# Tail of a GNN + MoE FFN kernel: regrouping of the closing layernorm tiles, and new semaphores and engines for the last chunk's scatter-adds

A Trainium2 kernel in raw Bass, reviewed for correctness before it was run.

## The reference

~~~python
import numpy as np
import jax
import jax.numpy as jnp
def _softmax(x, axis=-1):
    return jax.nn.softmax(x, axis=axis)
def _gelu(x):
    return jax.nn.gelu(x, approximate=True)
def _silu(x):
    return jax.nn.silu(x)
def _sigmoid(x):
    return jax.nn.sigmoid(x)
def _layernorm(x, axis=-1, eps=1e-05):
    m = jnp.mean(x, axis=axis, keepdims=True)
    v = jnp.var(x, axis=axis, keepdims=True)
    return (x - m) / jnp.sqrt(v + eps)
def _scatter_add(tgt, idx, src, axis=0):
    return tgt.at[idx].add(src)
def _segment_sum(src, seg, n):
    return jax.ops.segment_sum(src, seg, n)
kernel_name = 'mk_gnn_ffn_d1_gnn_r8_03ea4a'
def setup_inputs(seed: int=0):
    np.random.seed(seed)
    _w = jnp.asarray
    def _rec_inputs():
        import jax
        import jax.numpy as jnp
        _gk = jax.random.key(seed)
        x = -0.0003019 + 1 * jax.random.normal(jax.random.fold_in(_gk, 1), (1250, 1024), jnp.float32)
        src = jax.random.randint(jax.random.fold_in(_gk, 2), (20000,), 0, 1250, jnp.int32)
        dst = jax.random.randint(jax.random.fold_in(_gk, 3), (20000,), 0, 1250, jnp.int32)
        _o = jnp.argsort(dst, stable=True)
        src = src[_o]
        dst = dst[_o]
        return (x, src, dst)
    x, src, dst = _rec_inputs()
    def _L0_gnn_setup():
        import jax, jax.numpy as jnp
        import numpy as np
        N = 2500
        E = 40000
        D_IN = 1024
        D_OUT = 1024
        key = jax.random.key(seed)
        k1, k2, k3, k4 = jax.random.split(key, 4)
        x = jax.random.normal(k1, (N, D_IN), dtype=jnp.float32)
        edge_index = jax.random.randint(k2, (2, E), 0, N, dtype=jnp.int64)
        W = jax.random.normal(k3, (D_OUT, D_IN), dtype=jnp.float32) * (1.0 / np.sqrt(D_IN))
        b = jax.random.normal(k4, (D_OUT,), dtype=jnp.float32) * 0.01
        return {'x': x, 'edge_index': edge_index, 'W': W, 'b': b}
    _L0_gnn_all = _L0_gnn_setup()
    _L0_gnn_in = {k: v for k, v in _L0_gnn_all.items() if k in ('W', 'b')}
    del _L0_gnn_all
    def _L0_ffn_setup():
        import jax, jax.numpy as jnp
        import numpy as np
        B, S, H = (8, 1024, 1024)
        FF = 512
        E = 8
        TOP_K = 2
        LN_EPS = 1e-12
        def _layernorm(x, w, b):
            mu = jnp.mean(x, axis=-1, keepdims=True)
            var = jnp.mean(jnp.square(x - mu), axis=-1, keepdims=True)
            return (x - mu) * jax.lax.rsqrt(var + LN_EPS) * w + b
        key = jax.random.key(seed)
        ks = jax.random.split(key, 8)
        sc_h = 1.0 / np.sqrt(H)
        sc_ff = 1.0 / np.sqrt(FF)
        return {'hidden_states': jax.random.normal(ks[0], (B, S, H), jnp.float32), 'router_w': jax.random.normal(ks[1], (E, H), jnp.float32) * sc_h, 'router_b': jnp.zeros((E,), jnp.float32), 'w1': jax.random.normal(ks[2], (E, FF, H), jnp.float32) * sc_h, 'b1': jax.random.normal(ks[3], (E, FF), jnp.float32) * 0.01, 'w2': jax.random.normal(ks[4], (E, H, FF), jnp.float32) * sc_ff, 'b2': jax.random.normal(ks[5], (E, H), jnp.float32) * 0.01, 'ln_w': jnp.ones((H,), jnp.float32), 'ln_b': jnp.zeros((H,), jnp.float32)}
    _L0_ffn_all = _L0_ffn_setup()
    _L0_ffn_in = {k: v for k, v in _L0_ffn_all.items() if k in ('router_w', 'router_b', 'w1', 'b1', 'w2', 'b2', 'ln_w', 'ln_b')}
    del _L0_ffn_all
    return {'x': x, 'src': src, 'dst': dst, 'L0_gnn_W': _L0_gnn_in['W'], 'L0_gnn_b': _L0_gnn_in['b'], 'L0_ffn_router_w': _L0_ffn_in['router_w'], 'L0_ffn_router_b': _L0_ffn_in['router_b'], 'L0_ffn_w1': _L0_ffn_in['w1'], 'L0_ffn_b1': _L0_ffn_in['b1'], 'L0_ffn_w2': _L0_ffn_in['w2'], 'L0_ffn_b2': _L0_ffn_in['b2'], 'L0_ffn_ln_w': _L0_ffn_in['ln_w'], 'L0_ffn_ln_b': _L0_ffn_in['ln_b']}
def reference(x, src, dst, L0_gnn_W, L0_gnn_b, L0_ffn_router_w, L0_ffn_router_b, L0_ffn_w1, L0_ffn_b1, L0_ffn_w2, L0_ffn_b2, L0_ffn_ln_w, L0_ffn_ln_b):
    import jax
    import jax.numpy as jnp
    def _L0_gnn_ref(x, edge_index, W, b):
        import jax, jax.numpy as jnp
        import numpy as np
        N = 2500
        E = 40000
        D_IN = 1024
        D_OUT = 1024
        num_nodes = x.shape[0]
        self_idx = jnp.arange(num_nodes, dtype=edge_index.dtype)
        ei = jnp.concatenate([edge_index, jnp.stack([self_idx, self_idx], axis=0)], axis=1)
        row, col = (ei[0], ei[1])
        h = jnp.einsum('nd,od->no', x, W) + b
        deg = jnp.zeros((num_nodes,), dtype=h.dtype).at[row].add(1.0)
        deg_inv_sqrt = deg ** (-0.5)
        norm = deg_inv_sqrt[row] * deg_inv_sqrt[col]
        msg = norm[:, None] * h[col]
        out = jax.ops.segment_sum(msg, row, num_segments=num_nodes)
        return out
    def _L0_ffn_ref(hidden_states, router_w, router_b, w1, b1, w2, b2, ln_w, ln_b):
        import jax, jax.numpy as jnp
        import numpy as np
        B, S, H = (8, 1024, 1024)
        FF = 512
        E = 8
        TOP_K = 2
        LN_EPS = 1e-12
        def _layernorm(x, w, b):
            mu = jnp.mean(x, axis=-1, keepdims=True)
            var = jnp.mean(jnp.square(x - mu), axis=-1, keepdims=True)
            return (x - mu) * jax.lax.rsqrt(var + LN_EPS) * w + b
        b, s, h = hidden_states.shape
        flat = hidden_states.reshape(-1, h)
        logits = flat @ router_w.T + router_b
        topk_vals, topk_idx = jax.lax.top_k(logits, TOP_K)
        topk_w = jax.nn.softmax(topk_vals, axis=-1)
        out = jnp.zeros_like(flat)
        n_exp = w1.shape[0]
        for e in range(n_exp):
            cw = jnp.sum(jnp.where(topk_idx == e, topk_w, 0.0), axis=-1)
            y = jax.nn.gelu(flat @ w1[e].T + b1[e], approximate=False)
            y = y @ w2[e].T + b2[e]
            out = out + y * cw[:, None]
        out = out.reshape(b, s, h) + hidden_states
        return _layernorm(out, ln_w, ln_b)
    edge_index = jnp.stack([src, dst])
    x = x + _L0_gnn_ref(_layernorm(x, axis=-1), edge_index, L0_gnn_W, L0_gnn_b)
    x = x + _L0_ffn_ref(_layernorm(x, axis=-1)[None], L0_ffn_router_w, L0_ffn_router_b, L0_ffn_w1, L0_ffn_b1, L0_ffn_w2, L0_ffn_b2, L0_ffn_ln_w, L0_ffn_ln_b)[0]
    return x
_drawn_inputs = setup_inputs
def setup_inputs(seed=0):
    import zlib
    import numpy as np
    out = dict(_drawn_inputs(seed))
    spreads = {'L0_ffn_router_b': (0.0, 0.1), 'L0_ffn_ln_w': (1.0, 0.2), 'L0_ffn_ln_b': (0.0, 0.1)}
    factors = {'L0_gnn_b': 2.852, 'L0_ffn_b1': 24.252, 'L0_ffn_b2': 8.0}
    for name, (base, spread) in spreads.items():
        noise = np.random.default_rng([zlib.crc32(name.encode()), seed]).standard_normal(out[name].shape)
        drawn = base * np.exp(spread * noise) if base else spread * noise
        out[name] = jnp.asarray(drawn.astype(out[name].dtype))
    for name, factor in factors.items():
        out[name] = (out[name] * factor).astype(out[name].dtype)
    return out
~~~

## The kernel before

This version passed the check below.

Parts that the change does not touch are left out, as marked.

~~~python
from contextlib import ExitStack
import concourse.bass as bass
from concourse import mybir
from concourse.alu_op_type import AluOpType as ALU
F32 = mybir.dt.float32
F16 = mybir.dt.float16
F8 = mybir.dt.float8e4
I32 = mybir.dt.int32
U32 = mybir.dt.uint32
ACT = mybir.ActivationFunctionType
AXX = mybir.AxisListType.X
ds = bass.ds
P = 128
N = 1250
NT = -(-N // P)
NP = NT * P
D = 1024
DK = D // P
HALF = 512
E = 20000
EP = P
ET = -(-E // EP)
BIG = 1000.0
NE = 8
FF = 512
FK = FF // P
PIECES = 8
STAGES = 4
NW = 4 * NT
WD = P // 4
WK = NT * WD
MAIN = 5
RING = 16
EXTRA = 2
ETP = ET + MAIN + EXTRA
NSTEP = -(-(ET - MAIN) // EXTRA)
SPLIT = 4096
WORD = 20
NWORD = NW // WORD
OHW = P + WK
COUNT_GROUPS = (0, 1, 2, 3), (4, 5, 6, 7), (8, 9)
NG = len(COUNT_GROUPS)
PART_1, PART_2 = (0, 1), (2,)
STEP_BLOCKS = (0, 1), (2, 3), (4,), (5,), (6,), (7,), (8,), (9,)
NORM_GROUPS = (0,), (1,), (2, 3, 4, 5), (6, 7, 8, 9)
QUARTERS = 4
AGAIN = 4
WSCALE = 256.0
EPS1 = 1e-5
EPS2 = 1e-12
CT = 3
CH = CT * P
CPE = -(-N // CH)
CAP = CPE * CH
NROW = NP + CH
MAXC = NE + 2 * N // CH + 2
EXACT16 = 2048
RANGE_CONSTS, PE_CONSTS, EDGE_CONSTS, ALL_CONSTS = 4, 7, 8, 15
LAST_GROUPS = (0, 1, 2, 3), (4, 5, 6, 7), (8, 9)
ACT_TILES = (0, 1), (4, 5), (8,)
ADDED = LAST_GROUPS[0]
WHOLE = LAST_GROUPS[1] + LAST_GROUPS[2]
BASE = 336
CPT = CAP // P
BIG_STEPS = (EXACT16 // EP - 1 - MAIN) // EXTRA + 1
assert NWORD * WORD == NW and (MAIN + (BIG_STEPS - 1) * EXTRA) * EP < EXACT16
assert CPE & (CPE - 1) == 0
FIRST = 0, 1
FIRST_CH = len(FIRST) * P
FIRST_TILES = 7
PLAN = 32
EARLY = 4
W2AT = DK * FF
WB = 2 * PIECES * D
LO = PIECES * D
class Steps:
    def __init__(self, eng, sem):
        self.eng, self.sem, self.base, self.k = eng, sem, 0, 0
    def enter(self, base):
        self.base, self.k = base, 0
    def did(self, ins):
        self.k += 1
        ins.then_inc(self.sem, 1)
# ... lines 84 to 88 left out
def build(nc, x, src, dst, dst_rows, wst, b, router_w, router_b, b1, b2, ln_w, ln_b,
          x2_rows, cw_rows, acc_rows, slot_table, out):
    ctx = ExitStack()
    with ctx:
        def sb(name, shape, dt):
            return ctx.enter_context(nc.sbuf_tensor(name, shape, dt))
        def sem(name):
            return ctx.enter_context(nc.semaphore(name))
# ... lines 97 to 111 left out
        assert at + NP // 2 <= CT * D
        ident = sb("ident", [P, P], F32)
        ident16 = sb("ident16", [P, P], F16)
        ones16 = sb("ones16", [P, P], F16)
# ... lines 116 to 250 left out
        b2_row = [wbuf1[:, 2 * PIECES * D + i * 2 * D:2 * PIECES * D + (i + 1) * 2 * D].bitcast(F32) for i in range(2)]
        fin = [wbuf0[:, r * 2 * D:(r + 1) * 2 * D].bitcast(F32) if r < PIECES
               else stage[:, (r - PIECES) * D:(r - PIECES + 1) * D] for r in range(NT)]
        stats5 = oh_all[:, 0:NT * 12].rearrange("p (r s) -> p r s", s=12)
        mv5 = cw2[:, 0:2 * NT].rearrange("p (r s) -> p r s", s=2)
        sum5, minus5, square5 = [cw[:, i * NT:(i + 1) * NT] for i in range(3)]
        var5, std5, rstd5, q5 = [cw2[:, (2 + i) * NT:(3 + i) * NT] for i in range(4)]
        e_hi = [w[:, 0:PIECES * D] for w in (wbuf0, wbuf1)]
        e_lo = [w[:, PIECES * D:2 * PIECES * D] for w in (wbuf0, wbuf1)]
# ... lines 260 to 262 left out
        XT_AT = 2 * (NT - 2) * D
# ... lines 264 to 269 left out
        ps = ctx.enter_context(nc.psum_tensor("ps", [P, 8 * HALF], F32))
# ... lines 271 to 309 left out
        dis_done = sem("dis_done")
        down_done = sem("down_done")
        down_read = sem("down_read")
        dst_rows_in = sem("dst_rows_in")
        dve_step = sem("dve_step")
        dve_step3 = sem("dve_step3")
        dve_step4 = sem("dve_step4")
        dve_step5 = sem("dve_step5")
        e_lo_done = sem("e_lo_done")
        edges_in = sem("edges_in")
        finished = sem("finished")
        first_done = sem("first_done")
        first_hi_done = sem("first_hi_done")
        first_lo_done = sem("first_lo_done")
        gap_done = sem("gap_done")
        gap_exp = sem("gap_exp")
        gelu_done = sem("gelu_done")
        hs_hi_done = sem("hs_hi_done")
        hs_lo_done = sem("hs_lo_done")
        ids_in = sem("ids_in")
        last_adds = sem("last_adds")
        lin_done = sem("lin_done")
        lin_read = sem("lin_read")
        lnb_in = sem("lnb_in")
        mask_done = sem("mask_done")
        needs_done = sem("needs_done")
        onehot_done = sem("onehot_done")
        onehot_used = sem("onehot_used")
        out_added = sem("out_added")
        out_no_done = sem("out_no_done")
        out_stored = sem("out_stored")
        plans_done = sem("plans_done")
        pool_step4 = sem("pool_step4")
        raw_done = sem("raw_done")
        raw_read = sem("raw_read")
        ranges2_done = sem("ranges2_done")
        ranges_done = sem("ranges_done")
        rank_done = sem("rank_done")
        router_done = sem("router_done")
        rows_added = sem("rows_added")
        rstd5_done = sem("rstd5_done")
        rw_hi_done = sem("rw_hi_done")
        rw_lo_done = sem("rw_lo_done")
        scaled = sem("scaled")
        scattered = sem("scattered")
        scattered_first = sem("scattered_first")
# ... lines 356 to 371 left out
        w_scaled = sem("w_scaled")
        weighed = sem("weighed")
        x0_in = sem("x0_in")
        x1_in = sem("x1_in")
        x1b_done = sem("x1b_done")
        x2_first_stored = sem("x2_first_stored")
        x2_stored = sem("x2_stored")
# ... lines 379 to 397 left out
        gathered = [sem(f"gathered{i}") for i in range(CT)]
        added = [sem(f"added{i}") for i in range(CT)]
        extra_done = sem("extra_done")
        extra_used = sem("extra_used")
# ... lines 402 to 404 left out
        def settle(eng):
            eng.sem_inc(carrier, 1)
        def stored(eng, r):
            eng.wait_ge(x2_first_stored, 16 * min(r, FIRST_TILES))
# ... lines 409 to 419 left out
        def _(pool):
# ... lines 421 to 466 left out
            def add_lnb(r):
                rs = slice(r * D, (r + 1) * D)
                pool.wait_ge(xn_done, NT + r + 1)
                g.tensor_tensor(t[:, rs], t[:, rs], b_row[:], ALU.add).then_inc(x1b_done, 1)
            def gather_first(i, ids, tiles):
                g.indirect_dma_start(out=gx0[i], out_offset=None, in_=x2_rows[0:CH + tiles * P, :],
                                     in_offset=bass.IndirectOffsetOnAxis(ap=ids[:, i:i + 1].bitcast(U32), axis=0)
# ... lines 474 to 476 left out
            for r in range(NT + 2):
                if r < NT - 1:
                    xs_lo(NT + r)
                if 2 <= r:
# ... lines 481 to 487 left out
                    for n in range(2):
                        c = 2 * (r - 2) + n
                        g.indirect_dma_start(out=slot_table, out_offset=bass.IndirectOffsetOnAxis(
                            ap=slots[:, c:c + 1].bitcast(U32), axis=0), in_=token_no[:, r - 2:r - 1],
                            in_offset=None).then_inc(scattered_first if r - 2 < FIRST_TILES else scattered, 16)
                if 2 <= r < NT:
                    split_lo(PIECES + r - 2, e_hi[0], e_lo[0])
# ... lines 495 to 519 left out
            def chunk(c, ahead=None, last=False):
                if isinstance(c, int):
# ... lines 522 to 529 left out
                    chunk_ids(0, ids_out)
                else:
                    st4.enter(3 * c if last else 3 * c + 1)
                    for i in range(CT):
                        pool.wait_ge(added[i], 16 * c)
                    pool.sem_inc(rows_added, 1)
                    if last:
                        pool.sem_inc(last_adds, 1)
                    chunk_ids(c, ids_out)
                if ahead is not None:
                    for i in range(CT):
                        pool.wait_ge(gathered[i], 16 * c + 32)
                    pool.wait_ge(x4_done, DK * c + DK)
                    settle(pool)
                    chunk_ids(c + 2, ids)
                    gather(ahead)
                for i in range(CT):
                    pool.wait_ge(y_ready, CT * c + (i + 1))
                    settle(pool)
                    g.indirect_dma_start(out=acc_rows, out_offset=bass.IndirectOffsetOnAxis(
                        ap=ids_out[:, i:i + 1].bitcast(U32), axis=0), in_=y_out[i], in_offset=None,
                        compute_op=ALU.add).then_inc(added[i], 16)
                    if last and i:
                        pool.wait_ge(added[i - 1], 16 * c + 16)
                        pool.sem_inc(last_adds, 1)
                if not last:
                    pool.wait_ge(cw_copied, c + 1)
                    settle(pool)
                    chunk_ids(c + 1, ids_weights)
                    gather_weights(ids_weights)
                else:
                    pool.wait_ge(added[CT - 1], 16 * c + 16)
                    pool.sem_inc(last_adds, 1)
            last_1 = pool.value_load(lasts_i[0:1, 1:2], min_val=NE - 2, max_val=MAXC - 4)
            last_2 = pool.value_load(lasts_i[0:1, 2:3], min_val=NE - 3, max_val=MAXC - 5)
            chunk(0, gx0)
            with pool.Fori(0, last_2 // 2) as pair:
                chunk(pair * 2 + 1, gx)
                chunk(pair * 2 + 2, gx0)
            with pool.If(last_2 % 2):
                chunk(last_2, gx)
            chunk(last_1)
            chunk(c_last, last=True)
            g.iota(out_no, [[P, NT]], base=0, channel_multiplier=1).then_inc(out_no_done, 1)
            pool.wait_ge(out_no_done, 1)
            pool.wait_ge(out_stored, 16 * len(ADDED))
            for r in ADDED:
                pool.wait_ge(scaled, r + 1)
                g.indirect_dma_start(out=out, out_offset=bass.IndirectOffsetOnAxis(
                    ap=out_no[:, r:r + 1].bitcast(U32), axis=0), in_=fin[r], in_offset=None,
                    compute_op=ALU.add).then_inc(out_added, 16)
            pool.wait_ge(out_added, 16 * len(ADDED))
        @block.sync
        def _(sp):
# ... lines 584 to 623 left out
            for r in range(NT):
# ... lines 625 to 627 left out
                sp.wait_ge(xs_done, NT + r + 1)
                sp.dma_start(x2_rows[rows, :], xs.bitcast(F32)).then_inc(x2_first_stored if r < FIRST_TILES else x2_stored, 16)
                if r == FIRST_TILES + 1:
                    sp.wait_ge(scattered_first, 16 * 2 * FIRST_TILES)
                    sp.dma_start(ids_first[:], slot_table_v[:, 0, 0:len(FIRST)]).then_inc(ids_in, 16)
                if 2 <= r:
                    piece(PIECES + STAGES + r - 2, True)
            sp.wait_ge(cw_done, 1)
            sp.dma_start(cw_rows[CH:, :].rearrange("(r p) e -> p r e", p=P),
                         cw[:].rearrange("p (r e) -> p r e", e=NE)).then_inc(cw_stored, 16)
            sp.wait_ge(scattered, 16 * 2 * (NT - FIRST_TILES))
            sp.dma_start(ids[:], slot_table_v[:, 0, 0:CT]).then_inc(ids_in, 16)
            sp.dma_start(slot_ids_v, slot_table_v).then_inc(table_loaded, 16)
            pieces = wst.rearrange("i q p d -> (i q) p d")
            with sp.Fori(PIECES // STAGES * 2 + 1, (NE + 1) * PIECES // STAGES) as u:
                for s in range(STAGES):
                    sp.wait_ge(e_lo_done, u * STAGES + (s - STAGES + 1 - 2 * PIECES))
                    sp.dma_start(stage[:, s * D:(s + 1) * D], pieces[ds(u * STAGES + s, 1)].rearrange("o p d -> (o p) d")
                                 ).then_inc(stage_in[s], 16)
            sp.wait_ge(x1b_done, NT)
            for r in ADDED:
                sp.dma_start(out[r * P:(r + 1) * P, :], t[:, r * D:(r + 1) * D]).then_inc(out_stored, 16)
            sp.wait_ge(e_lo_done, (NE - 1) * PIECES)
            sp.wait_ge(needs_done, 1)
            for r in range(NT):
                sp.wait_ge(last_adds, sp.value_load(needs[0:1, r:r + 1], min_val=1, max_val=CT + 1))
                settle(sp)
                sp.dma_start(fin[r], acc_rows[CH + r * P:CH + (r + 1) * P, :]).then_inc(fin_in[r], 16)
            for n, r in enumerate(WHOLE):
                sp.wait_ge(finished, n + 1)
                sp.dma_start(out[r * P:(r + 1) * P, :], fin[r]).then_inc(out_stored, 16)
            sp.wait_ge(out_stored, 16 * NT)
        @block.scalar
        def _(act):
            a = nc.scalar
            scaled_of = Steps(act, w_scaled)
            def split_hi(q, hi):
                s, j = q % STAGES, q % PIECES
                piece = stage[:, s * D:(s + 1) * D]
                act.wait_ge(stage_in[s], (q // STAGES) * 16 + 16)
                scaled_of.link(a.activation(piece, piece, ACT.Copy, scale=WSCALE))
                a.activation(hi[:, j * D:(j + 1) * D], piece, ACT.Copy).then_inc(w_hi_done, 1)
            def sqrt_var(r):
                act.wait_ge(var_done, len(NORM_GROUPS) + r + 1)
                a.activation(std[:, 1:2], std[:, 0:1], ACT.Sqrt).then_inc(std_done, 1)
            def weight_hi(q):
                act.wait_ge(stage_in[q % STAGES], (q // STAGES) * 16 + 16)
                a.activation(w_hi[:, q * D:(q + 1) * D], stage[:, q % STAGES * D:(q % STAGES + 1) * D], ACT.Copy,
                             scale=WSCALE).then_inc(w_hi_done, 1)
            def norm_std(n):
                cs = slice(NORM_GROUPS[n][0], NORM_GROUPS[n][-1] + 1)
                act.wait_ge(var_done, n + 1)
                a.activation(std5[:, cs], var5[:, cs], ACT.Sqrt).then_inc(std_done, 1)
            def xs_hi(m):
                act.wait_ge(xn_done, m + 1)
                if m:
                    act.wait_ge(xt_done, m)
                a.activation(xs[:, 0:D], xn, ACT.Copy).then_inc(xs_hi_done, 1)
            def raw_out(w):
                m, j = w // 4, w % 4
# ... lines 688 to 691 left out
                with act.If(big):
                    if m >= 2:
                        act.wait_ge(raw_lo_done, m - 1)
                    a.activation(raw32, strip, ACT.Copy).then_inc(raw32_done, 1)
                a.activation(hi, strip, ACT.Copy).then_inc(raw_read, 1)
            def count_hi(m, groups):
                for g in groups:
                    his = COUNT_GROUPS[g]
                    q, at = NG * m + g, m * NP + his[0] * P
                    act.wait_ge(count_done, q + 1)
                    a.activation(ct_hi[:, at:at + len(his) * P], count_ps[q % 2][:, 0:len(his) * P], ACT.Copy
                                 ).then_inc(count_hi_read, 1)
            def xt_hi(m):
                act.wait_ge(xt_done, m + 1)
                a.activation(xt[:, m % 2 * 2 * D:m % 2 * 2 * D + D], xt_ps, ACT.Copy).then_inc(xt_hi_done, 1)
            def h_out(m, lin_ps=lin_ps):
                act.wait_ge(lin_done, m + 1)
                a.activation(t[:, m * D:(m + 1) * D], lin_ps, ACT.Copy, scale=1.0 / WSCALE).then_inc(lin_read, 1)
            act.wait_ge(consts_done, RANGE_CONSTS + 1)
            a.activation(hold[:, 1:2], span[:, 7:8], ACT.Sqrt)
            act.wait_ge(b_in, 16)
            a.activation(bias2[0:1, :], bias_row, ACT.Copy, scale=WSCALE).then_inc(bias_hi_done, 1)
            weight_hi(0)
            norm_std(0)
# ... lines 716 to 761 left out
            act.wait_ge(deg_summed, 1)
            a.activation(deg_s[:], deg_f[:], ACT.Sqrt).then_inc(deg_sqrt, 1)
            act.wait_ge(spare_in, 1 + 16 * 3 * CT)
            act.wait_ge(dis_done, 1)
            def hs_hi(m):
                a.activation(hs[:, ds(m * 2 * D, D)], t[:, ds(m * D, D)], ACT.Copy,
                             scale=dis[:, ds(m, 1)]).then_inc(hs_hi_done, 1)
            act.wait_ge(lin_read, NT - 1)
            for m in range(NT - 1):
# ... lines 771 to 774 left out
            act.wait_ge(consts_in, 16 * 5)
            a.activation(rw_hi[:], rw[:], ACT.Copy, scale=WSCALE).then_inc(rw_hi_done, 1)
            for r in range(NT + 1):
                if r >= 1:
                    act.wait_ge(x2t_done, r)
                    act.wait_ge(router_done, r - 1)
                    a.activation(x2t[:, 0:D], x2t_ps, ACT.Copy).then_inc(x2t_hi_done, 1)
                if r < NT:
                    sqrt_var(r)
                    act.wait_ge(xn_done, NT + r + 1)
                    act.wait_ge(x2t_done, r)
                    stored(act, r)
                    a.activation(xs[:, 0:D], xn, ACT.Copy).then_inc(xs_hi_done, 1)
                if 2 <= r < NT:
                    split_hi(PIECES + r - 2, e_hi[0])
# ... lines 790 to 801 left out
            def turned(c, j, at=0):
                act.wait_ge(x4_done, c * DK + (j + 1))
                a.activation(x4[:, j * 2 * CH + at:(2 * j + 1) * CH], x4_ps[j % 2][:, at:], ACT.Copy
                             ).then_inc(x4_hi_done, 1)
            def piece_hi(e, j, split):
                s = j % STAGES
                act.wait_ge(stage_in[s], (e + 2) * (16 * PIECES // STAGES) + 16 * (j // STAGES + 1))
                a.activation(split[:, j * D:(j + 1) * D], stage[:, s * D:(s + 1) * D], ACT.Copy,
                             scale=WSCALE).then_inc(w_hi_done, 1)
            for j in range(2, DK):
                first_turned(j)
# ... lines 813 to 817 left out
            for j in range(DK):
                turned(0, j, FIRST_CH)
            def chunk(c, e, split, first=False, last=False):
                if split is not None and not first:
                    for j in range(EARLY):
                        piece_hi(e, j, split)
                for f in range(FK):
                    act.wait_ge(up_done, c * FK + (f + 1))
                    settle(act)
                    a.activation(y32[:, f * CH:(f + 1) * CH], up_ps[f], ACT.Gelu, bias=b1t[:, ds(e * FK + f, 1)],
                                 scale=1.0 / WSCALE).then_inc(gelu_done, 1)
                if last:
                    return
                for j in range(DK):
                    turned(c + 1, j)
                    if split is not None and 2 <= j < 2 + PIECES - EARLY:
                        piece_hi(e, EARLY + j - 2, split)
            def next_bias(e, h, c0):
# ... lines 836 to 838 left out
            def expert(e, h, split):
                plan = act.value_load(plans[0:1, ds(e, 1)], min_val=0, max_val=PLAN ** 2 * 4 - 1)
                c0, c1 = plan // (4 * PLAN), plan // 4 % PLAN
                act.wait_ge(down_done, c0 * (2 * CT) + 1)
                if isinstance(e, int) and e == NE - 1:
                    settle(act)
                    c_last = act.value_load(last_chunk[:], min_val=NE - 1, max_val=MAXC - 3)
                    with act.If(c_last > c0):
                        with act.Fori(c0, c_last) as c:
                            chunk(c, e, None)
                    chunk(c_last, e, None, last=True)
                else:
                    next_bias(e, h, c0)
                    chunk(c0, e, split)
# ... lines 853 to 858 left out
                with act.Fori(1, end_first) as c:
                    chunk(c, 0, None)
            act.wait_ge(plans_done, 1)
            expert(1, 1, e_hi[0])
            with act.Fori(1, NE // 2 - 1) as pair:
                for h in range(2):
                    expert(pair * 2 + h, h, e_hi[1 - h])
            expert(NE - 2, 0, e_hi[1])
            expert(NE - 1, 1, None)
            st5 = Steps(act, act_step5)
            junk = [gx[i][:, 0:D] for i in range(2)]
            def sums_of(n):
                for r in ACT_TILES[n]:
                    act.wait_ge(fin_in[r], 16)
                    st5.link(a.activation(junk[0], fin[r], ACT.Copy, accum_out=sum5[:, r:r + 1]))
                    st5.link(a.activation(minus5[:, r:r + 1], sum5[:, r:r + 1], ACT.Copy, scale=-1.0 / D))
                    st5.did(a.activation(junk[1], fin[r], ACT.Square, bias=minus5[:, r:r + 1],
                                         accum_out=square5[:, r:r + 1]))
                st5.wait()
                cs = slice(ACT_TILES[n][0], ACT_TILES[n][-1] + 1)
                a.activation(square5[:, cs], square5[:, cs], ACT.Copy, scale=1.0 / D).then_inc(square5_done, 1)
            sums_of(0)
            for n, tiles in enumerate(LAST_GROUPS):
                cs = slice(tiles[0], tiles[-1] + 1)
                act.wait_ge(var5_done, n + 1)
                a.activation(std5[:, cs], var5[:, cs], ACT.Sqrt).then_inc(std5_done, 1)
                if n + 1 < len(ACT_TILES):
                    sums_of(n + 1)
                if tiles[0] not in ADDED:
                    continue
                act.wait_ge(rstd5_done, n + 1)
                for r in tiles:
                    act.wait_ge(weighed, r + 1)
                    a.activation(fin[r], fin[r], ACT.Copy, scale=rstd5[:, r:r + 1]).then_inc(scaled, 1)
        @block.vector
        def _(dve):
            v = nc.vector
            step = Steps(dve, dve_step)
            def newton(r, x, q, steps):
                steps.link(v.tensor_tensor(q, r, x, ALU.mult))
                steps.link(v.tensor_tensor(q, q, r, ALU.mult))
                steps.link(v.tensor_scalar(q, q, -0.5, 1.5, ALU.mult, ALU.add))
                return v.tensor_tensor(r, r, q, ALU.mult)
            def newton_col(r, x, q, steps):
                steps.link(v.tensor_scalar(q, r, x, r, ALU.mult, ALU.mult))
                steps.link(v.tensor_scalar(q, q, -0.5, 1.5, ALU.mult, ALU.add))
                return v.tensor_scalar(r, r, q, None, ALU.mult)
            def carry_wait(col):
                v.tensor_copy(hold[:, 0:1], col)
            def layernorm_stats(xm, eps, steps):
                steps.did(v.bn_stats(stats[:, 0:6], xm[0]))
                steps.did(v.bn_stats(stats[:, 6:12], xm[1]))
                steps.wait()
                carry_wait(stats[:, 0:1])
                steps.link(v.bn_aggr(mv[:], stats[:]))
# ... lines 914 to 924 left out
            def norm_rstd(n):
                cs = slice(NORM_GROUPS[n][0], NORM_GROUPS[n][-1] + 1)
                dve.wait_ge(std_done, n + 1)
                step.link(v.reciprocal(rstd5[:, cs], std5[:, cs]))
                step.link(newton(rstd5[:, cs], var5[:, cs], q5[:, cs], step))
            def xn_of(m):
                v.tensor_scalar(xn, t[:, m * D:(m + 1) * D], mv5[:, m, 0:1], rstd5[:, m:m + 1],
                                ALU.subtract, ALU.mult).then_inc(xn_done, 1)
            def xs_lo(m):
                dve.wait_ge(xs_hi_done, m + 1)
                v.scalar_tensor_tensor(xs[:, D:], xn, 1.0, xs[:, 0:D], ALU.mult, ALU.subtract).then_inc(xs_done, 1)
            def weight_lo(q):
                s, cs = q % STAGES, slice(q * D, (q + 1) * D)
                dve.wait_ge(w_hi_done, q + 1)
                v.scalar_tensor_tensor(w_lo[:, cs], stage[:, s * D:(s + 1) * D], WSCALE, w_hi[:, cs],
                                       ALU.mult, ALU.subtract).then_inc(w_lo_done, 1)
            v.memset(ident[:], 0.0).then_inc(blank, 1)
            v.memset(tri, 1.0).then_inc(blank, 1)
            v.memset(ident16[:], 0.0).then_inc(blank, 1)
# ... lines 944 to 1263 left out
            def add_lnb(r):
                rs = ds(r * D, D)
                v.tensor_tensor(t[:, rs], t[:, rs], b_row[:], ALU.add).then_inc(x1b_done, 1)
            def piece_lo(e, j, split):
                hi, lo = split
# ... lines 1269 to 1287 left out
            v.tensor_copy(plans[:], plans_f[:]).then_inc(plans_done, 1)
            def chunk(c, e, h, split, first=False, last=False):
                st4.enter(c * LINKS4)
                if split is not None and not first:
# ... lines 1292 to 1324 left out
                v.tensor_copy(hold[:, 1:2], hold[:, 0:1]).then_inc(y_ready_b2, 1)
                if split is not None and not first:
                    add_lnb(e)
                    for r, at in ((0, 1), (NT - 3, NE - 2)):
                        if isinstance(e, int) and e == at:
                            add_lnb(r)
            LINKS4 = FK
            def expert(e, h, pair, split):
                plan = dve.value_load(plans[0:1, ds(e, 1)], min_val=0, max_val=PLAN ** 2 * 4 - 1)
                c0, c1 = plan // (4 * PLAN), plan // 4 % PLAN
                dve.wait_ge(b2_in[h], pair * 16 + 16)
                if isinstance(e, int) and e == NE - 1:
                    settle(dve)
                    c_last = dve.value_load(last_chunk[:], min_val=NE - 1, max_val=MAXC - 3)
                    with dve.If(c_last > c0):
                        with dve.Fori(c0, c_last) as c:
                            chunk(c, e, h, None)
                    chunk(c_last, e, h, None, last=True)
                else:
                    chunk(c0, e, h, split)
                    with dve.If(c1 > c0 + 1):
# ... lines 1346 to 1367 left out
            def weigh(r):
                by_act = any(r in pair for pair in ACT_TILES)
                mean, centre = (minus5[:, r:r + 1], ALU.add) if by_act else (mv5[:, r, 0:1], ALU.subtract)
                v.scalar_tensor_tensor(fin[r], fin[r], mean, lnw_row[:], centre, ALU.mult).then_inc(weighed, 1)
            for n, tiles in enumerate(LAST_GROUPS):
                own = tiles
                if n < len(ACT_TILES):
                    own = tiles[len(ACT_TILES[n]):]
                cs = slice(own[0], own[-1] + 1)
                for r in own:
                    dve.wait_ge(fin_in[r], 16)
                    st5.did(v.bn_stats(stats5[:, r, 0:6], fin[r][:, 0:HALF]))
                    st5.did(v.bn_stats(stats5[:, r, 6:12], fin[r][:, HALF:D]))
                st5.wait()
                for r in own:
                    st5.did(v.bn_aggr(mv5[:, r, :], stats5[:, r, :]))
                st5.wait()
                ins = v.tensor_scalar(var5[:, cs], mv5[:, cs, 1], EPS2, None, ALU.add)
                if n < len(ACT_TILES):
                    st5.did(ins)
                    cs = slice(tiles[0], own[0])
                    dve.wait_ge(square5_done, n + 1)
                    ins = v.tensor_scalar(var5[:, cs], square5[:, cs], EPS2, None, ALU.add)
                    st5.wait()
                ins.then_inc(var5_done, 1)
                cs = slice(tiles[0], tiles[-1] + 1)
                for r in tiles[:-1]:
                    weigh(r)
                dve.wait_ge(std5_done, n + 1)
                dve.wait_ge(var5_done, n + 1)
                st5.link(v.reciprocal(rstd5[:, cs], std5[:, cs]))
                newton(rstd5[:, cs], var5[:, cs], q5[:, cs], st5).then_inc(rstd5_done, 1)
                weigh(tiles[-1])
                if tiles[0] in WHOLE:
                    dve.wait_ge(x1b_done, NT)
                    dve.wait_ge(rstd5_done, n + 1)
                    for r in tiles:
                        dve.wait_ge(weighed, r + 1)
                        v.scalar_tensor_tensor(fin[r], fin[r], rstd5[:, r:r + 1], t[:, r * D:(r + 1) * D],
                                               ALU.mult, ALU.add).then_inc(finished, 1)
        @block.tensor
        def _(pe):
            mm = nc.tensor.matmul
            pe.wait_ge(consts_done, PE_CONSTS)
            pe.wait_ge(spans_cols, 1)
            for i, vv in enumerate((first_v, last_v)):
                for h in range(2):
                    ins = nc.tensor.transpose(misc_ps[:, (2 * i + h) * P:(2 * i + h + 1) * P], vv[:, h, :], ident[:])
            ins.then_inc(spans_tr, 1)
            pe.wait_ge(spans_n, 1)
            mm(misc_ps[0:1, 0:NW], span[0:NW, 5:6], tri[0:NW, :], start=True, stop=True)
            mm(misc_ps[0:1, NW:2 * NW], span[0:NW, 5:6], ident[0:NW, 0:NW], start=True, stop=True)
            mm(misc_ps[0:1, 2 * NW:3 * NW], span[0:NW, 3:4], ident[0:NW, 0:NW], start=True,
               stop=True).then_inc(spans_ps, 1)
            def transposed(out, rows):
                for j in range(DK):
                    for h in range(2):
                        ins = mm(out[:, j * P:(j + 1) * P], rows[:, h * D + j * P:h * D + (j + 1) * P], ident16[:],
# ... lines 1426 to 1476 left out
            def linear(m, quarter, out=lin_ps):
                if quarter == 0:
                    pe.wait_ge(xt_lo_done, m + 1)
                    if m and out is lin_ps:
                        pe.wait_ge(lin_read, m)
                per = 2 * DK // QUARTERS
# ... lines 1483 to 1585 left out
            def rank(r):
# ... lines 1587 to 1597 left out
                ins.then_inc(rank_done, 1)
            def turn_first(j, tiles):
                for i in tiles:
                    if j == 0:
# ... lines 1602 to 1650 left out
            def up_rest(c, w):
                pe.wait_ge(x4_lo_done, c * DK + (DK + 2))
                def step(j):
                    for f in range(FK):
# ... lines 1655 to 1659 left out
                        mm(o, wbufs[:, ws], x_lo, start=False, stop=False, skip_group_check=True)
                        mm(o, wbufs[:, ws_lo], x_hi, start=False, stop=not first, skip_group_check=True)
                step(0)
                with pe.Fori(1, DK) as j:
                    step(j)
            def down(c, w, last=False):
                if not last:
                    turn4(c + 1, 0)
                    turn4(c + 1, 1)
                for i in range(CT):
                    for n in range(2):
# ... lines 1671 to 1680 left out
                        ins.then_inc(down_done, 1)
                        if not last:
                            turn4(c + 1, k + 2)
            def half_of(c):
# ... lines 1685 to 1701 left out
            pe.wait_ge(slots_done, NT)
            for j in range(2):
                turn_first(j, range(len(FIRST), CT)).then_inc(x4_done, 1)
            up(0, 0, first=FIRST_CH)
            pe.wait_ge(chunks_done, 1)
            pe.wait_ge(plans_done, 1)
            c_last = pe.value_load(last_chunk[:], min_val=NE - 1, max_val=MAXC - 3)
            with pe.Fori(0, c_last) as c:
                weights_ready(chunk_downs, c)
                down(c, half_of(c))
                e = pe.value_load(chunk_at[0:1, ds(c + 1, 1)], min_val=0, max_val=NE * CPE - 1) // CPE
                w = e % 2 * WB
                plan = pe.value_load(plans[0:1, ds(e, 1)], min_val=0, max_val=PLAN ** 2 * 4 - 1)
                pe.wait_ge(gelu_done, c * FK + 2 * FK)
                settle(pe)
                weights_ready(chunk_ups, c + 1)
                with pe.If(plan % 4):
                    up_rest(c + 1, w)
                up(c + 1, w, BASE)
            weights_ready(chunk_downs, c_last)
            down(c_last, half_of(c_last), True)
def kernel(x, src, dst, L0_gnn_W, L0_gnn_b, L0_ffn_router_w, L0_ffn_router_b, L0_ffn_w1, L0_ffn_b1, L0_ffn_w2,
           L0_ffn_b2, L0_ffn_ln_w, L0_ffn_ln_b):
    import numpy as np
    import concourse.bacc as bacc
    from concourse.bass_utils import run_bass_kernel_spmd
    x = np.asarray(x)
    xp = np.zeros((NP, D), np.float32)
    xp[:N] = x
    src, dst = np.asarray(src), np.asarray(dst)
    def edge_tiles(a, behind):
        rows = np.full((ET * EP,), behind, a.dtype)
        rows[:E] = a
        return rows.reshape(ET, EP)
    wst = np.zeros((NE + 1, PIECES, P, D), np.float32)
    wst[0] = np.asarray(L0_gnn_W).T.reshape(PIECES, P, D)
    w1 = np.asarray(L0_ffn_w1).transpose(0, 2, 1).reshape(NE, DK // 2, 2, P, FF)
    wst[1:, :DK // 2] = w1.transpose(0, 1, 3, 2, 4).reshape(NE, DK // 2, P, D)
    wst[1:, DK // 2:] = np.asarray(L0_ffn_w2).transpose(0, 2, 1).reshape(NE, FK, P, D)
    arrays = {
        "x": xp,
        "src": np.ascontiguousarray(edge_tiles(src, -1).T),
        "dst": np.ascontiguousarray(edge_tiles(dst, -1).T),
# ... lines 1745 to 1756 left out
    args = {k: nc.dram_tensor(k + "_in", a.shape, mybir.dt.from_np(a.dtype), kind="ExternalInput").ap()
            for k, a in arrays.items()}
    y = nc.dram_tensor("out_dram", (NP, D), F32, kind="ExternalOutput").ap()
    scratch = {
        "x2_rows": nc.dram_tensor("x2_rows", (NROW, D), F32).ap(),
        "cw_rows": nc.dram_tensor("cw_rows", (NROW, NE), F32).ap(),
        "acc_rows": nc.dram_tensor("acc_rows", (NROW, D), F32).ap(),
        "slot_table": nc.dram_tensor("slot_table", (NE * CAP, 1), I32).ap(),
# ... lines 1765 to 1769 left out
~~~

## The change

The change shortens the end of the kernel. Pool no longer waits for each scatter-add of the last chunk. Those DMAs signal their own semaphores `last_added[i]`, and SP and PE turn the completions into `last_adds`, which gates the loads of the finished rows. The ten closing layernorm tiles are regrouped 3/4/3 so that ACT takes two tiles' statistics in every group, and a small `Sqrt` activation brings its table in before the first sums.

~~~diff
--- before.py
+++ after.py
@@ -55,12 +55,12 @@
 NROW = NP + CH
 MAXC = NE + 2 * N // CH + 2
 EXACT16 = 2048
 RANGE_CONSTS, PE_CONSTS, EDGE_CONSTS, ALL_CONSTS = 4, 7, 8, 15
-LAST_GROUPS = (0, 1, 2, 3), (4, 5, 6, 7), (8, 9)
-ACT_TILES = (0, 1), (4, 5), (8,)
-ADDED = LAST_GROUPS[0]
-WHOLE = LAST_GROUPS[1] + LAST_GROUPS[2]
+LAST_GROUPS = (0, 1, 2), (3, 4, 5, 6), (7, 8, 9)
+ACT_TILES = (0, 1), (3, 4), (7, 8)
+ADDED = LAST_GROUPS[0] + LAST_GROUPS[1][:1]
+WHOLE = LAST_GROUPS[1][1:] + LAST_GROUPS[2]
 BASE = 336
 CPT = CAP // P
 BIG_STEPS = (EXACT16 // EP - 1 - MAIN) // EXTRA + 1
 assert NWORD * WORD == NW and (MAIN + (BIG_STEPS - 1) * EXTRA) * EP < EXACT16
@@ -327,8 +327,9 @@
         hs_hi_done = sem("hs_hi_done")
         hs_lo_done = sem("hs_lo_done")
         ids_in = sem("ids_in")
         last_adds = sem("last_adds")
+        last_added = [sem(f"last_added{i}") for i in range(CT)]
         lin_done = sem("lin_done")
         lin_read = sem("lin_read")
         lnb_in = sem("lnb_in")
         mask_done = sem("mask_done")
@@ -547,20 +548,14 @@
                     pool.wait_ge(y_ready, CT * c + (i + 1))
                     settle(pool)
                     g.indirect_dma_start(out=acc_rows, out_offset=bass.IndirectOffsetOnAxis(
                         ap=ids_out[:, i:i + 1].bitcast(U32), axis=0), in_=y_out[i], in_offset=None,
-                        compute_op=ALU.add).then_inc(added[i], 16)
-                    if last and i:
-                        pool.wait_ge(added[i - 1], 16 * c + 16)
-                        pool.sem_inc(last_adds, 1)
+                        compute_op=ALU.add).then_inc(last_added[i] if last else added[i], 16)
                 if not last:
                     pool.wait_ge(cw_copied, c + 1)
                     settle(pool)
                     chunk_ids(c + 1, ids_weights)
                     gather_weights(ids_weights)
-                else:
-                    pool.wait_ge(added[CT - 1], 16 * c + 16)
-                    pool.sem_inc(last_adds, 1)
             last_1 = pool.value_load(lasts_i[0:1, 1:2], min_val=NE - 2, max_val=MAXC - 4)
             last_2 = pool.value_load(lasts_i[0:1, 2:3], min_val=NE - 3, max_val=MAXC - 5)
             chunk(0, gx0)
             with pool.Fori(0, last_2 // 2) as pair:
@@ -648,8 +643,10 @@
             for r in ADDED:
                 sp.dma_start(out[r * P:(r + 1) * P, :], t[:, r * D:(r + 1) * D]).then_inc(out_stored, 16)
             sp.wait_ge(e_lo_done, (NE - 1) * PIECES)
             sp.wait_ge(needs_done, 1)
+            sp.wait_ge(last_added[0], 16)
+            sp.sem_inc(last_adds, 1)
             for r in range(NT):
                 sp.wait_ge(last_adds, sp.value_load(needs[0:1, r:r + 1], min_val=1, max_val=CT + 1))
                 settle(sp)
                 sp.dma_start(fin[r], acc_rows[CH + r * P:CH + (r + 1) * P, :]).then_inc(fin_in[r], 16)
@@ -876,21 +873,21 @@
                                          accum_out=square5[:, r:r + 1]))
                 st5.wait()
                 cs = slice(ACT_TILES[n][0], ACT_TILES[n][-1] + 1)
                 a.activation(square5[:, cs], square5[:, cs], ACT.Copy, scale=1.0 / D).then_inc(square5_done, 1)
+            a.activation(minus5[:, NT - 1:NT], ident[:, 0:1], ACT.Sqrt)
             sums_of(0)
             for n, tiles in enumerate(LAST_GROUPS):
                 cs = slice(tiles[0], tiles[-1] + 1)
                 act.wait_ge(var5_done, n + 1)
                 a.activation(std5[:, cs], var5[:, cs], ACT.Sqrt).then_inc(std5_done, 1)
                 if n + 1 < len(ACT_TILES):
                     sums_of(n + 1)
-                if tiles[0] not in ADDED:
-                    continue
-                act.wait_ge(rstd5_done, n + 1)
                 for r in tiles:
-                    act.wait_ge(weighed, r + 1)
-                    a.activation(fin[r], fin[r], ACT.Copy, scale=rstd5[:, r:r + 1]).then_inc(scaled, 1)
+                    if r in ADDED:
+                        act.wait_ge(rstd5_done, n + 1)
+                        act.wait_ge(weighed, r + 1)
+                        a.activation(fin[r], fin[r], ACT.Copy, scale=rstd5[:, r:r + 1]).then_inc(scaled, 1)
         @block.vector
         def _(dve):
             v = nc.vector
             step = Steps(dve, dve_step)
@@ -1397,12 +1394,12 @@
                 dve.wait_ge(var5_done, n + 1)
                 st5.link(v.reciprocal(rstd5[:, cs], std5[:, cs]))
                 newton(rstd5[:, cs], var5[:, cs], q5[:, cs], st5).then_inc(rstd5_done, 1)
                 weigh(tiles[-1])
-                if tiles[0] in WHOLE:
-                    dve.wait_ge(x1b_done, NT)
-                    dve.wait_ge(rstd5_done, n + 1)
-                    for r in tiles:
+                for r in tiles:
+                    if r in WHOLE:
+                        dve.wait_ge(x1b_done, NT)
+                        dve.wait_ge(rstd5_done, n + 1)
                         dve.wait_ge(weighed, r + 1)
                         v.scalar_tensor_tensor(fin[r], fin[r], rstd5[:, r:r + 1], t[:, r * D:(r + 1) * D],
                                                ALU.mult, ALU.add).then_inc(finished, 1)
         @block.tensor
@@ -1719,8 +1716,11 @@
                     up_rest(c + 1, w)
                 up(c + 1, w, BASE)
             weights_ready(chunk_downs, c_last)
             down(c_last, half_of(c_last), True)
+            for i in range(1, CT):
+                pe.wait_ge(last_added[i], 16)
+                pe.sem_inc(last_adds, 1)
 def kernel(x, src, dst, L0_gnn_W, L0_gnn_b, L0_ffn_router_w, L0_ffn_router_b, L0_ffn_w1, L0_ffn_b1, L0_ffn_w2,
            L0_ffn_b2, L0_ffn_ln_w, L0_ffn_ln_b):
     import numpy as np
     import concourse.bacc as bacc
~~~

## The check

The check is the build for the chip, then a run in the instruction-level simulator with its race detector on. The run must end, and the outputs must be finite and agree with the reference within bounds. The ways it can end:

A. it passes
B. a data race: two accesses to the same memory (SBUF, PSUM or DRAM) that nothing orders, a PSUM bank conflict among them
C. a semaphore race: a wait that different increments can meet, or an increment or clear that is not ordered with a wait and can change what the wait sees
D. deadlock or hang: instructions wait on each other for ever, whether the build finds the cycle, the simulator stops, or the run times out
E. NaN or inf turns up in an output or on the way
F. wrong values: finite, but they differ from the reference by more than the check allows
G. a read of memory that was never written or still holds another tile's data, or an access out of bounds
H. the build refuses the kernel: no space, an operand or instruction that the hardware rules do not allow, or a check of the builder such as low-precision accumulation
I. the chip stops the program with an error

## The review, before the run

**`last_adds` (least trusted).** Before, Pool made all four increments. Now there are three sources:
- A: Pool, beside `rows_added`.
- B: SP, after `sp.wait_ge(last_added[0], 16)`.
- C and D: PE, after `last_added[1]` and `last_added[2]`.

The only waiter is SP, with `needs[r]` from 1 to 4.

A precedes the last chunk's scatters in Pool's program, so it precedes B, C and D. B precedes every such wait in SP's program. At any wait, A and B therefore already count for 2. Value 3 needs C, and value 4 needs D, because D follows C on PE. Each value keeps its old meaning.

B and C/D are not ordered with each other, however. A detector that ignores SP's program order could say that A+C also meets a wait for 2. That makes this the main risk. The counts themselves are sound.

**`added[i]`.** The last chunk no longer increments it. The visible waits are `16 * c` at the head of a chunk, covered by the c earlier chunks, and none asks for the last one. Some DVE lines are not shown, but reuse of `y_out` in chunk c needs only earlier adds.

**Scatters in flight.** Three may now overlap in the last chunk, as in every other chunk. Their completions are still waited for, by SP (0) and PE (1, 2), so none outlives the kernel unobserved.

**Pool after the last scatter.** `g.iota(out_no, ...)` now runs while the adds may still read `y_out` and `ids_out`. `out_no` looks like a view of another buffer that is not shown. It would race only if it lay in one of those two. Earlier readers are ordered through the last `y_ready` wait.

**Loads into `fin`.** These overwrite `wbuf0` and `stage`. Every load now follows `last_added[0]`, hence tile 0's `y_ready` and the part of PE's last `down` for tile 0, so for a load with need 1 the order is stronger than before. `e_lo_done` still covers the staging pieces. The read of `acc_rows` for need 3 or 4 is ordered through PE's wait and increment.

**Dummy Sqrt.** It writes `minus5` column 9, which no tile uses because tile 9 belongs to DVE. It reads `ident`, whose column 0 holds 0 and 1, so the result is finite. It runs before `fin_in[0]`, earlier than any former tail write to `cw`. The visible DMA read of `cw` is long finished by then: Pool gathers weights from `cw_rows`, and later gathers reach ACT through PE. A hidden alias of that column would be a race.

**Groups.**
- `ADDED` is still 0–3 and `WHOLE` still 4–9.
- `own` becomes (2), (5,6), (9). ACT's slices 0:2, 3:5 and 7:9 are contiguous, so `var5` is filled for all ten columns.
- `weigh` still runs in ascending tile order, so `weighed >= r + 1` means tile r.
- `scaled` counts 0, 1, 2 in the first group and 3 in the second. `finished` counts 4, 5, 6, then 7, 8, 9, matching `enumerate(WHOLE)`.
- Tile 3 is scaled only by ACT, and DVE skips it through `if r in WHOLE`.

**Deadlock.** ACT gives `std5_done` 1, runs `sums_of(1)` (`fin_in[3]`, `fin_in[4]`), then waits for `rstd5_done` 1 and `weighed` 1–3. DVE can supply all of these. In the second group `var5_done` 2 needs `square5_done` 2, already given, and `sums_of(2)` needs only loads. PE waits after its final `down`, which nothing it waits for can block.

**In-place hazards.** `weigh` writes `fin[r]` after `square5_done` for ACT's tiles and after `st5.wait()` for DVE's own. ACT's scale waits for `rstd5_done` and `weighed`. Both `junk` buffers are chained by `st5.link`.

**`out_stored >= 64` on Pool.** The four early stores are issued well before the tail. Later stores share the semaphore, as they did in the passing version.

**Resources and numerics.** There are three more semaphores against the 256 on the core (the Trainium skill's overview page), of which some are reserved. The arithmetic is the same, with only a different split of tiles between bn_stats and ACT's sum and square.

A 0.62, B 0.07, C 0.22, D 0.03, E 0.01, F 0.02, G 0.01, H 0.02, I 0.00

Forecast: A.

## The result

The version passed the check. It also gave the right result on a Trainium2 chip.

## An earlier try

An earlier version of this change failed with a data race:

~~~text
RaceCondition: Single-core race (core 0)
WRITE(hold) without proper synchronization with prior op WRITE(hold) which is DVE instruction #1217, but this WRITE is only synchronized with DVE instructions through #1216.
Prior Instruction I-9802 : DVE TensorCopy wait:S[y_ready]>=R[DVE_tmp_9799] out=[dt.float32@hold_set+1:[[2, 128], [1, 1]]] in=[dt.float32@hold_set:[[2, 128], [1, 1]]]  update:S[y_ready_b2]++1
Current Instruction I-3460 : ACT Activation out=[dt.float32@hold_set+1:[[2, 128], [1, 1]]] in=[dt.float32@hold_set:[[2, 128], [1, 1]], 0, 1, 0] func=ActivationFunctionType.Sqrt 
~~~

From that version to this one:

~~~diff
--- before.py
+++ after.py
@@ -868,19 +868,19 @@
                 for r in ACT_TILES[n]:
                     act.wait_ge(fin_in[r], 16)
                     st5.link(a.activation(junk[0], fin[r], ACT.Copy, accum_out=sum5[:, r:r + 1]))
                     st5.link(a.activation(minus5[:, r:r + 1], sum5[:, r:r + 1], ACT.Copy, scale=-1.0 / D))
                     st5.did(a.activation(junk[1], fin[r], ACT.Square, bias=minus5[:, r:r + 1],
                                          accum_out=square5[:, r:r + 1]))
                 st5.wait()
                 cs = slice(ACT_TILES[n][0], ACT_TILES[n][-1] + 1)
                 a.activation(square5[:, cs], square5[:, cs], ACT.Copy, scale=1.0 / D).then_inc(square5_done, 1)
-            a.activation(hold[:, 1:2], hold[:, 0:1], ACT.Sqrt)
+            a.activation(minus5[:, NT - 1:NT], ident[:, 0:1], ACT.Sqrt)
             sums_of(0)
             for n, tiles in enumerate(LAST_GROUPS):
                 cs = slice(tiles[0], tiles[-1] + 1)
                 act.wait_ge(var5_done, n + 1)
                 a.activation(std5[:, cs], var5[:, cs], ACT.Sqrt).then_inc(std5_done, 1)
                 if n + 1 < len(ACT_TILES):
                     sums_of(n + 1)
                 for r in tiles:
                     if r in ADDED:
~~~

## Which parts matter

Each of these was run through the same check:

- the change without its part at lines 887 to 892 (from `if tiles[0] not in ADDED:`) of the kernel before: failed with a data race ("RaceCondition: Single-core race (core 0) / READ(wbufs) without proper synchronization with prior op WRITE(wbufs) which is DVE instruction #1271, but this READ is only synchronized with DVE instructions through #1269. / Prior Instruction I-10245 : DVE TensorScalarPtr wait:S[weighed]>=5 out=[dt.float32@wbufs_set+4096:[[18432, 128], [1, 1024]]] in=[dt.float32@wbufs_set+4096:[[18432, 128], [1, 1024]], dt.float32@cw2_set+44:[[80, 128], [1, 1]], dt.float32@t_set+4096:[[10240, 128], [1, 1024]]] op0=AluOpType.mult reverse0=False op1=AluOpType.add reverse1=False ")
- the change without its part at lines 1401 to 1723 (from `if tiles[0] in WHOLE:`) of the kernel before: deadlocked ("DeadlockException: Deadlock detected! / simulate(): machine quiescent with 27 timeline(s) still parked — deadlock: /   core 0 I-10210: parked on SemWait { wait: SyncWait { sync_type: semaphore, id: 228, ant_name: Some("fin_in5"), wait_mode: sem_ge_imm, wait_value: Some(16), wait_reg: None }, receive_overhead_ns: 7 }")

## Why

**`last_adds`, the gate of the tail loads.** In the version that passed, it has three incrementers and one waiter, SP.
- Pool's `pool.sem_inc(last_adds, 1)` stands before the last chunk's scatters.
- SP's own increment follows `sp.wait_ge(last_added[0], 16)`. That count comes from a DMA that Pool issues after its increment.
- When SP reaches the first `sp.wait_ge(last_adds, ...)`, the value is therefore at least 2, always from the same two increments.
- Value 3 needs PE's increment for `last_added[1]`. Value 4 needs PE's second, which follows the first in PE's program.

No wait can be met by a different set. With the increments for scatters 1 and 2 on two different engines, value 3 could have come from either one (not run).

**PE's increments.** One run left out both PE's loop and DVE's new per-tile test, and it deadlocked with a timeline parked on `fin_in5`. The only printed wait on that semaphore is DVE's, since tile 5 is among DVE's own tiles (5, 6).
- DVE reaches that wait only after group 0, so tiles 0 to 2 had been loaded.
- Without PE, `last_adds` stops at 2. SP stands at the wait before the load of tile 3, 4 or 5, in front of the load that DVE needs, and no increment is left in the program. The output does not say which of the three tiles.
- DVE's old test `if tiles[0] in WHOLE:` selects nothing in group 0, as the new one does, and in group 1 it comes later in DVE's code than the parked wait, so it did not cause this deadlock. By the code it would have skipped tiles 4 to 6 and left SP short of `finished` (not run alone).

**The mixed group (3, 4, 5, 6).** Tile 3 is in `ADDED`; tiles 4 to 6 are in `WHOLE`. ACT must scale only tile 3 and DVE must finish only 4 to 6, which `if r in ADDED:` and `if r in WHOLE:` do.
- The run with ACT's old test kept `tiles[0] not in ADDED`. Since 3 is in `ADDED`, ACT went on to scale the whole group, and a race followed.
- The printed prior write is DVE's finish of tile 4: `weighed` >= 5 is r + 1, `t_set+4096` is 4 × 1024, and `cw2_set+44` is `rstd5` column 4. The reader's text is not printed; by the code it is ACT's scaling of `fin[4]`.

**The early `Sqrt`.** The earlier try wrote `hold[:, 1:2]`, which DVE also writes in every chunk but the last with `v.tensor_copy(hold[:, 1:2], hold[:, 0:1])`. ACT was ordered with DVE only through #1216, and the write was #1217. The new target, `minus5[:, NT - 1:NT]`, is column 9. Tile 9 takes its mean from `mv5`, so nothing in the printed tail uses that column. The source, `ident`, is only read here.

**New slices.** `own = tiles[len(ACT_TILES[n]):]` and `slice(tiles[0], own[0])` require ACT's tiles to lead each group without a gap. They do: (0, 1) then 2, (3, 4) then 5 and 6, (7, 8) then 9. All ten `var5` columns are written.

**Scatters.** Each of the last three has its own semaphore, so a constant 16 is the full count. The printed waits on `added[i]` reach only 16 × c, which the earlier chunks supply.

**What is not settled.** SP's and Pool's halves of the new scheme were not left out alone. Where `out_no` lies is not printed; the pass shows only that the detector accepted the earlier `iota`. Pool's `out_stored` wait for 64 shares its semaphore with later stores, and what keeps those from filling the count is not traced here.

## On a chip

This version gave the right result on a Trainium2 chip, by the result shown, but that does not cover every timing. Pool's `pool.wait_ge(out_stored, 16 * len(ADDED))` counts a semaphore that the later `WHOLE` stores also raise, and the Trainium skill's page "DMA: Bandwidth & Descriptors" says that DMAs in flight on one semaphore can fill each other's count. By the code this sharing was there before the change.

## The review in hindsight

The forecast was right. The step that decided it was the count on `last_adds`: "At any wait, A and B therefore already count for 2. Value 3 needs C, and value 4 needs D". The per-tile split was also read correctly: "Tile 3 is scaled only by ACT, and DVE skips it through `if r in WHOLE`". The run with ACT's old test shows the cost of getting ACT's side of that split wrong.

There is one real weakness. After proving that A and B precede every wait, the review kept 0.22 on C with "A detector that ignores SP's program order could say that A+C also meets a wait for 2". The wait and increment B are both SP's, in program order, so in the kernel itself this was already closed by the line `sp.sem_inc(last_adds, 1)` standing before the loop of loads; only whether the detector honours that order was open.

For `out_stored` the review leaned on "as they did in the passing version" and did not name what orders the stores. The result does not contradict it.

## What to carry to other kernels

When a counting semaphore gets incrementers on several engines, write down for each wait value which increments can make it up; there must be only one set, fixed for example by program order or by a wait in front. When tiles are regrouped so that one group mixes two finishing paths, test each tile on both engines: a test on the group's first tile let two engines touch the same tile here. A dummy instruction still writes real memory: check that every other read or write of its target, by an engine or a DMA, is ordered with it, since a shared scratch column raced in the earlier try.
